# Second-step unit maxima moved from the Vector engine to GpSimd, with the GpSimd rank loop re-interleaved per unit

A Trainium2 kernel in raw Bass, reviewed for correctness before it was run.

## The reference

~~~python
import numpy as np
import jax
import jax.numpy as jnp
def _softmax(x, axis=-1):
    return jax.nn.softmax(x, axis=axis)
def _gelu(x):
    return jax.nn.gelu(x, approximate=True)
def _silu(x):
    return jax.nn.silu(x)
def _sigmoid(x):
    return jax.nn.sigmoid(x)
def _layernorm(x, axis=-1, eps=1e-05):
    m = jnp.mean(x, axis=axis, keepdims=True)
    v = jnp.var(x, axis=axis, keepdims=True)
    return (x - m) / jnp.sqrt(v + eps)
def _scatter_add(tgt, idx, src, axis=0):
    return tgt.at[idx].add(src)
def _segment_sum(src, seg, n):
    return jax.ops.segment_sum(src, seg, n)
kernel_name = 'mk_adj_resnorm_d1_adj_r2_8183cb'
def setup_inputs(seed: int=0):
    np.random.seed(seed)
    _w = jnp.asarray
    def _rec_inputs():
        import jax
        import jax.numpy as jnp
        _gk = jax.random.key(seed)
        x = -0.0005207 + 1.001 * jax.random.normal(jax.random.fold_in(_gk, 1), (4096, 128), jnp.float32)
        _w = (1.0 + jnp.arange(4096, dtype=jnp.float32)) ** (-0.5)
        _w = _w / _w.mean()
        _pij = jnp.clip(0.000976562 * _w[:, None] * _w[None, :], 0.0, 1.0)
        _a = jax.random.uniform(jax.random.fold_in(_gk, 2), (4096, 4096)) < _pij
        _a = jnp.logical_or(_a, jnp.eye(4096, dtype=bool))
        _af = _a.astype(jnp.float32)
        _af = _af * jax.random.uniform(jax.random.fold_in(_gk, 3), (4096, 4096), jnp.float32, 0.05, 1)
        adj = _af
        return (x, adj)
    x, adj = _rec_inputs()
    def _L0_gnn_setup():
        import jax, jax.numpy as jnp
        import numpy as np
        D_IN = 128
        D_ATTN = 64
        STEPS = 2
        TOP_P = 0.9
        TAU = 1.0
        LN_EPS = 1e-05
        N_NODES = 4096
        def _top_p_attention(X, W1, W2, W3):
            q = X @ W1.T @ W2.T
            k = X @ W3.T
            logits = q @ k.T / TAU
            probs = jax.nn.softmax(logits, axis=-1)
            idx = jnp.argsort(-probs, axis=-1)
            sp = jnp.take_along_axis(probs, idx, axis=-1)
            cs = jnp.cumsum(sp, axis=-1)
            keep_sorted = cs - sp < TOP_P
            rows = jnp.arange(probs.shape[0])[:, None]
            mask = jnp.zeros(probs.shape, dtype=bool).at[rows, idx].set(keep_sorted)
            A = probs * mask
            return A / jnp.maximum(A.sum(-1, keepdims=True), 1e-12)
        key = jax.random.key(seed)
        ks = jax.random.split(key, 8)
        N, d, da, steps = (N_NODES, D_IN, D_ATTN, STEPS)
        X = jax.random.normal(ks[0], (N, d), dtype=jnp.float32)
        S = jax.random.uniform(ks[1], (N, N), dtype=jnp.float32)
        W1 = jax.random.normal(ks[2], (da, d), dtype=jnp.float32) / np.sqrt(d)
        W2 = jax.random.normal(ks[3], (da, da), dtype=jnp.float32) / np.sqrt(da)
        W3 = jax.random.normal(ks[4], (da, d), dtype=jnp.float32) / np.sqrt(d)
        U1 = jax.random.normal(ks[5], (steps, d, d), dtype=jnp.float32) / np.sqrt(d)
        U2 = jax.random.normal(ks[6], (steps, d, d), dtype=jnp.float32) / np.sqrt(d)
        ln_g = jnp.ones((d,), dtype=jnp.float32)
        ln_b = jnp.zeros((d,), dtype=jnp.float32)
        return {'X': X, 'S': S, 'W1': W1, 'W2': W2, 'W3': W3, 'U1': U1, 'U2': U2, 'ln_g': ln_g, 'ln_b': ln_b}
    _L0_gnn_all = _L0_gnn_setup()
    _L0_gnn_in = {k: v for k, v in _L0_gnn_all.items() if k in ('W1', 'W2', 'W3', 'U1', 'U2', 'ln_g', 'ln_b')}
    del _L0_gnn_all
    return {'x': x, 'adj': adj, 'L0_gnn_W1': _L0_gnn_in['W1'], 'L0_gnn_W2': _L0_gnn_in['W2'], 'L0_gnn_W3': _L0_gnn_in['W3'], 'L0_gnn_U1': _L0_gnn_in['U1'], 'L0_gnn_U2': _L0_gnn_in['U2'], 'L0_gnn_ln_g': _L0_gnn_in['ln_g'], 'L0_gnn_ln_b': _L0_gnn_in['ln_b']}
def reference(x, adj, L0_gnn_W1, L0_gnn_W2, L0_gnn_W3, L0_gnn_U1, L0_gnn_U2, L0_gnn_ln_g, L0_gnn_ln_b):
    import jax
    import jax.numpy as jnp
    def _L0_gnn_ref(X, S, W1, W2, W3, U1, U2, ln_g, ln_b):
        import jax, jax.numpy as jnp
        import numpy as np
        D_IN = 128
        D_ATTN = 64
        STEPS = 2
        TOP_P = 0.9
        TAU = 1.0
        LN_EPS = 1e-05
        N_NODES = 4096
        def _top_p_attention(X, W1, W2, W3):
            q = X @ W1.T @ W2.T
            k = X @ W3.T
            logits = q @ k.T / TAU
            probs = jax.nn.softmax(logits, axis=-1)
            idx = jnp.argsort(-probs, axis=-1)
            sp = jnp.take_along_axis(probs, idx, axis=-1)
            cs = jnp.cumsum(sp, axis=-1)
            keep_sorted = cs - sp < TOP_P
            rows = jnp.arange(probs.shape[0])[:, None]
            mask = jnp.zeros(probs.shape, dtype=bool).at[rows, idx].set(keep_sorted)
            A = probs * mask
            return A / jnp.maximum(A.sum(-1, keepdims=True), 1e-12)
        N = X.shape[0]
        R = S + jnp.eye(N, dtype=X.dtype)
        R = R / R.sum(-1, keepdims=True)
        Z = jnp.zeros_like(X)
        Xf = X
        Xa = X
        for n in range(STEPS):
            A = _top_p_attention(Xa, W1, W2, W3)
            Xf = R @ Xf
            Xa = A @ Xa
            Z = Z + Xf @ U1[n].T + Xa @ U2[n].T
        h = X + Z
        mu = h.mean(-1, keepdims=True)
        var = jnp.mean((h - mu) ** 2, axis=-1, keepdims=True)
        return (h - mu) / jnp.sqrt(var + LN_EPS) * ln_g + ln_b
    x = _layernorm(x + _L0_gnn_ref(x, adj, L0_gnn_W1, L0_gnn_W2, L0_gnn_W3, L0_gnn_U1, L0_gnn_U2, L0_gnn_ln_g, L0_gnn_ln_b), axis=-1)
    return x
_drawn_inputs = setup_inputs
def setup_inputs(seed=0):
    import zlib
    import numpy as np
    out = dict(_drawn_inputs(seed))
    spreads = {'L0_gnn_ln_g': (1.0, 0.2), 'L0_gnn_ln_b': (0.0, 0.1)}
    factors = {}
    for name, (base, spread) in spreads.items():
        noise = np.random.default_rng([zlib.crc32(name.encode()), seed]).standard_normal(out[name].shape)
        drawn = base * np.exp(spread * noise) if base else spread * noise
        out[name] = jnp.asarray(drawn.astype(out[name].dtype))
    for name, factor in factors.items():
        out[name] = (out[name] * factor).astype(out[name].dtype)
    return out
~~~

## The kernel before

This version passed the check below.

Parts that the change does not touch are left out, as marked.

~~~python
import math
from contextlib import ExitStack
import concourse.bass as bass
from concourse import mybir
FP32 = mybir.dt.float32
FP32R = mybir.dt.float32r
BF16 = mybir.dt.bfloat16
INT32 = mybir.dt.int32
ALU = mybir.AluOpType
ACT = mybir.ActivationFunctionType
AX = mybir.AxisListType
def gnn_kernel(
    nc: bass.Bass,
    x: bass.AP,
    xT: bass.AP,
    adj: bass.AP,
    adjT: bass.AP,
    w1: bass.AP,
    w2T: bass.AP,
    w3T: bass.AP,
    u1T: bass.AP,
    u2T: bass.AP,
# ... lines 23 to 25 left out
):
    N, D = x.shape
    DA = w1.shape[0]
    STEPS = u1T.shape[1]
    P = 128
    T = N // P
    BI = adjT.shape[3]
    NB = N // BI
    TB = BI // P
    JT = N // P
    UNIT = 1024
    NU = N // UNIT
    UB = TB * NU
    MU = JT // 2
    CHUNK = 256
    CU = UNIT // CHUNK
    NC8 = NU * CU * 8
    TOPS = [32] + [64] * (STEPS - 1)
    WIDES = [UNIT] + [CHUNK] * (STEPS - 1)
    MOST = max(TOPS)
    RING = 4
    JQ = JT // 8
    PARTS = JT // JQ
    assert JT == 2 * UB
    assert UB % 3 == 1 and NB % 3 == 2
    TOP_P = 0.9
    LN_EPS = 1e-5
    SPAN = 10.75
    assert (1 - TOP_P) / N > 2.0 ** -15.5
    FIRST = 4
    NEXT = 40
    BIAS = 10.0
    FINE = 23
    FLOOR = -20.0
    NONE = 1 << 20
    LOWEST = -1e30
    PAIRS = NB // 2
    SWEEPS = 1 + -(-(N - P * PAIRS) // (P * (PAIRS - 1)))
    LIST = N + (PAIRS - 1) * P
    LAG1 = 3
    HALF = N // 2
    PREP_ROWS, PREP_Q, PREP_LOGITS = 8, 9, 10
    assert SWEEPS * (PAIRS - 1) * P + 2 * P <= LIST and LIST % P == 0
    ctx = ExitStack()
    with ctx:
        def sb(name, shape, dt=FP32):
            return ctx.enter_context(nc.sbuf_tensor(name, shape, dt))
        def pb(name, shape, dt=FP32):
            return ctx.enter_context(nc.psum_tensor(name, shape, dt))
        def sem(name):
            return ctx.enter_context(nc.semaphore(name))
        xa_dram = nc.dram_tensor("xa_dram", [N, D], FP32, kind="Internal").ap()
        list_dram = [nc.dram_tensor(f"list_dram{s}", [LIST, 2], INT32, kind="Internal").ap() for s in range(STEPS)]
        cut_dram = [nc.dram_tensor(f"cut_dram{s}", [N, 1], FP32, kind="Internal").ap() for s in range(STEPS)]
        top_dram = [nc.dram_tensor(f"top_dram{s}", [P * T, 1], FP32, kind="Internal").ap() for s in range(STEPS)]
        ref_dram = nc.dram_tensor("ref_dram", [P * T, 1], FP32, kind="Internal").ap()
        norm_dram = [nc.dram_tensor(f"norm_dram{s}", [P * T, 1], FP32, kind="Internal").ap() for s in range(STEPS)]
# ... lines 83 to 186 left out
        xgs = sb("xgs", [P, 2, D])
        hrefs = sb("hrefs", [P, 2])
        htops = sb("htops", [P, 2])
        hcuts = sb("hcuts", [P, 2])
        hnorms = sb("hnorms", [P, 2])
        hpart = sb("hpart", [P, 2])
        hrun = sb("hrun", [P, NEXT])
        hkeep = sb("hkeep", [P, NEXT])
        parts = sb("parts", [P, TB, 6])
        moments = sb("moments", [P, TB, 2])
        nmean = sb("nmean", [P, TB])
        offset = sb("offset", [P, TB])
        var = sb("var", [P, TB])
        rstd = sb("rstd", [P, TB])
        power = sb("power", [P, TB])
        def mqA(i):
            return mq[:, bass.ds(i % 2, 1), 0, :].rearrange("p o c -> p (o c)")
        def mqB(i, rows):
            return mq[rows, bass.ds(i % 2, 1), 1, :].rearrange("p o c -> p (o c)")
        rowexp = adj_in[:].rearrange("p (h r) a b -> p h (r a b)", h=2)
        natural = adj_in[:].rearrange("p (h r) a b -> p h (r a b)", h=2)
        flowT = z[:].rearrange("p t d -> p (t d)")
        NAT = N // 4
        NAT_LAG = 6
        ZT = TB // 2
        rest_in = ebuf[:, 0:N // UNIT, :].rearrange("p a b -> p (a b)").rearrange("p (k c e) -> p c k e", k=8, c=N // CHUNK)
        spare = xf[:].rearrange("p (a t) d -> p a (t d)", a=N // UNIT)
        part_rest = spare[:, 0:2, :].rearrange("p a b -> p (a b)")
        part_in = part_rest.rearrange("p (k c e) -> p c k e", k=8, c=HALF // CHUNK)
        def raw_unit(n):
            return ebuf[:, n % 3, :]
# ... lines 218 to 222 left out
        psT = pb("psT", [P, TB, D])
        psQ = psT[:].rearrange("p t d -> p (t d)")
        psS = psQ
        z_pair = psT[:].rearrange("p (e w) d -> p e w d", w=2)
        loaded = sem("loaded")
        loaded_first = sem("loaded_first")
        ready = sem("ready")
        pool_c = sem("pool_c")
        met = sem("met")
        chain_p = sem("chain_p")
        w_ps, w_sb = sem("w_ps"), sem("w_sb")
        chain_v = sem("chain_v")
        stats_v = sem("stats_v")
        sorted_v = sem("sorted_v")
        wiped = sem("wiped")
        stored = sem("stored")
        def step_sems(s):
            names = ["k_ps", "k_act", "k_dve"]
            names += ["r_q_ps", "r_q_hi", "r_q_lo", "r_q_hi2", "r_q_lo2", "r_l_ps", "r_exp_done", "r_o_sb"]
            names += ["umax", "adj_used", "self_in"]
            names += ["st_rel", "st_prob", "st_half", "st_ehalf", "st_hard", "st_cut", "st_before", "st_tally", "st_place"]
            names += ["listed", "cut_out", "counted"]
            names += ["h_gid", "h_x", "h_ref", "h_xt", "h_xts", "h_q", "h_qhi", "h_qlo",
                      "h_flag", "h_flags", "h_mid", "h_log", "h_cut", "h_norm", "h_out"]
            names += ["m_q_ps", "m_q_hi", "m_q_lo", "m_o_sb"]
            names += ["norm_in", "cut_in", "cut_used", "masked", "mixed"]
            if s == 0:
                names += ["h_l", "h_exp", "h_done", "m_l_ps", "m_exp_done"]
                names += ["r_n_ps", "r_n_sb", "m_n_ps", "m_y_sb", "m_yt_ps", "m_yt_sb", "xa_out"]
                names += ["sum_act", "sum_dve", "xf_scaled"]
            else:
                names += ["slot_full", "slot_read", "h_read"]
                names += ["r_z_ps", "r_zo_sb", "r_zx_sb", "r_z_sb", "m_z_ps", "m_z_add", "var_sb", "rstd_sb", "centred", "normed", "res_sb"]
            signals = {name: sem(f"{name}{s}") for name in names}
            signals["adj_in"] = [sem(f"adj_in{s}_{k}") for k in range(RING)]
            if s == 0:
                signals["nat_in"] = [sem(f"nat_in_{k}") for k in range(2)]
            return signals
        S = [step_sems(s) for s in range(STEPS)]
        block = ctx.enter_context(nc.Block())
        LOADS_FIRST, LOADS = 5, 5
        def cols(i, w=BI):
            return bass.ds(i * w, w)
        def buffer(k, units):
            return 1 if k == units - 1 and units % 3 == 1 else k % 3
        def user_before(k, units):
            before = [b for b in range(-units, k) if buffer(b % units, units) == buffer(k, units)]
# ... lines 270 to 281 left out
        SLOT = sweep_slots()
        SW, AHEAD = len(SLOT), 2 * NU
        PT = PAIRS - 1
        def prepared_in(p):
            return p + 2 if p < PAIRS - 2 else PT + 1
        def tile_slot(c):
            return (1, 0, 1, 0, 0)[c]
# ... lines 289 to 296 left out
        def _(sp):
# ... lines 298 to 303 left out
            for s in range(STEPS):
                sp.dma_start(list_dram[s].rearrange("(p t) c -> p (t c)", p=P), fresh[:]).then_inc(wiped, 16)
            for s in range(STEPS):
                g = S[s]
                def rank_loads(i, first):
                    for r in range(PARTS):
                        if not (first and r < RING):
                            sp.wait_ge(g["adj_used"], i * PARTS + r - RING + 1)
                        elif s > 0:
                            sp.wait_ge(S[0]["sum_act"], 2 * (T - 1 + r // 2))
                            sp.wait_ge(S[0]["sum_dve"], 2 * (T - 1 + r // 2))
                        sp.dma_start(adj_in[:, r % RING], adjT[i, :, r * JQ:(r + 1) * JQ, :]).then_inc(g["adj_in"][r % RING], 16)
                def rank_store(i):
                    sp.wait_ge(g["st_cut"], i + 1)
# ... lines 318 to 391 left out
        def _(pool):
# ... lines 393 to 412 left out
            link(nc.gpsimd.affine_select(out=before[:], in_=ones[:], compare_op=ALU.is_gt, fill=0.0,
                                         base=0, pattern=[[1, P]], channel_multiplier=-1))
            link(nc.gpsimd.iota(ids[:, :, 0], pattern=[[P, T]], base=0, channel_multiplier=1))
            link(nc.gpsimd.iota(ids[:, :, 1], pattern=[[1, T]], base=0, channel_multiplier=T))
            link(nc.gpsimd.iota(sign[DA:DA + 2, :], pattern=[[0, 1]], base=1, channel_multiplier=-2,
                                allow_small_or_imprecise_dtypes=True))
            link(nc.gpsimd.memset(power[:], -0.5))
            pool.sem_inc(ready, 1)
            for s in range(STEPS):
                g = S[s]
                source = x if s == 0 else xa_dram
                if s == 0:
                    pool.wait_ge(wiped, 16 * STEPS)
                def add_self(i):
                    pool.wait_ge(g["adj_in"][i % RING], (i * (PARTS // RING) + i // RING) * 16 + 16)
                    pool.sem_inc(met, 1)
                    for t in range(TB):
                        square = adj_in[:, i % RING, t, t * P:(t + 1) * P]
                        last = nc.gpsimd.tensor_tensor(square, square, ident[:], ALU.add)
                        last.then_inc(g["self_in"], 1)
                def add_x(i, h):
                    pool.wait_ge(g["r_zo_sb"], 2 * i + h + 1)
                    pool.sem_inc(met, 1)
                    rows = slice(i * TB + h * ZT, i * TB + (h + 1) * ZT)
                    nc.gpsimd.tensor_tensor(t2[:, 0:ZT, :], t2[:, 0:ZT, :], xn[:, rows, :], ALU.add).then_inc(g["r_zx_sb"], 1)
                assert JQ == TB and PARTS == NB
                add_self(0)
                for i in range(NB):
                    if i < RING - 1:
                        add_self(i + 1)
                    if s > 0:
                        add_x(i, 0)
                    if RING - 1 <= i < NB - 1:
                        add_self(i + 1)
                    if s > 0:
                        add_x(i, 1)
                    pool.wait_ge(g["st_place"], i + 1)
                    for t in range(i * TB, (i + 1) * TB):
                        nc.gpsimd.indirect_dma_start(
                            out=list_dram[s], out_offset=bass.IndirectOffsetOnAxis(ap=place[:, t:t + 1], axis=0),
                            in_=ids[:, t, :], in_offset=None,
                            bounds_check=N - 1, oob_is_err=False).then_inc(g["listed"], 16)
                pool.wait_ge(g["listed"], 16 * T)
                if s > 0:
                    pool.wait_ge(S[s - 1]["xa_out"], 16 * NB)
                pool.wait_ge(g["counted"], 1)
                if s == 0:
                    tiles = pool.value_load(count[0:1, 0:1], min_val=1, max_val=T)
                    def gather(n):
                        pool.dma_start(gid[:], list_dram[s][bass.ds(n * P, P), :]).then_inc(g["h_gid"], 16)
                        pool.wait_ge(g["h_gid"], n * 16 + 16)
                        pool.sem_inc(met, 1)
                        for dst, src, at in ((xg, source, 0), (href, cut_dram[s], 0), (htop, top_dram[s], 1)):
                            if dst is href:
                                pool.wait_ge(g["cut_out"], 48 * NB)
                            nc.gpsimd.indirect_dma_start(
                                out=dst[:], out_offset=None, in_=src,
                                in_offset=bass.IndirectOffsetOnAxis(ap=gid[:, at:at + 1], axis=0),
                                bounds_check=N - 1, oob_is_err=False).then_inc(g["h_x"], 16)
                    gather(0)
                    with pool.Fori(0, tiles) as c:
                        pool.wait_ge(g["h_x"], c * 48 + 48)
                        pool.sem_inc(met, 1)
                        link(nc.gpsimd.tensor_copy(gid_out[:], gid[:]))
                        link(nc.gpsimd.tensor_copy(htop_out[:], htop[:]))
# ... lines 478 to 480 left out
                        pool.wait_ge(g["h_exp"], c * NU + NU)
                        pool.sem_inc(met, 1)
                        gather(c + 1)
                        pool.wait_ge(g["h_cut"], c + 1)
                        pool.wait_ge(g["h_norm"], c + 1)
                        pool.wait_ge(g["h_x"], c * 48 + 96)
                        pool.sem_inc(met, 1)
                        nc.gpsimd.indirect_dma_start(
                            out=cut_dram[s], out_offset=bass.IndirectOffsetOnAxis(ap=gid_out[:, 0:1], axis=0),
                            in_=hcut[:], in_offset=None, bounds_check=N - 1, oob_is_err=False).then_inc(g["h_out"], 16)
                        nc.gpsimd.indirect_dma_start(
                            out=norm_dram[s], out_offset=bass.IndirectOffsetOnAxis(ap=gid_out[:, 1:2], axis=0),
                            in_=hnorm[:], in_offset=None, bounds_check=N - 1, oob_is_err=False).then_inc(g["h_out"], 16)
                        pool.wait_ge(g["h_out"], c * 32 + 32)
                    pool.sem_inc(g["h_done"], 1)
                else:
                    sweeps = pool.value_load(count[0:1, 0:1], min_val=1, max_val=SWEEPS)
                    def gather_tile(r, c):
                        st = tile_slot(c)
                        if c >= 2:
                            pool.wait_ge(g["h_out"], r * (PT * 32) + (c if c == PT + 1 else c - 1) * 32)
                        pool.dma_start(gids[:, st, :], list_dram[s][bass.ds(r * (PT * P) + c * P, P), :]).then_inc(g["h_gid"], 16)
                        pool.wait_ge(g["h_gid"], r * (PT * 16) + (c + 1) * 16)
                        pool.sem_inc(met, 1)
                        nc.gpsimd.indirect_dma_start(
                            out=xgs[:, st, :], out_offset=None, in_=source,
                            in_offset=bass.IndirectOffsetOnAxis(ap=gids[:, st, 0:1], axis=0),
                            bounds_check=N - 1, oob_is_err=False).then_inc(g["h_x"], 16)
                        pool.wait_ge(g["cut_out"], 64 * NB)
                        for dst, src in ((hrefs, ref_dram), (htops, top_dram[s])):
                            nc.gpsimd.indirect_dma_start(
                                out=dst[:, st:st + 1], out_offset=None, in_=src,
                                in_offset=bass.IndirectOffsetOnAxis(ap=gids[:, st, 1:2], axis=0),
                                bounds_check=N - 1, oob_is_err=False).then_inc(g["h_ref"], 16)
                    def tile_store(r, c):
                        st = tile_slot(c)
# ... lines 517 to 520 left out
                        nc.gpsimd.indirect_dma_start(
                            out=cut_dram[s], out_offset=bass.IndirectOffsetOnAxis(ap=gids[:, st, 0:1], axis=0),
                            in_=hcuts[:, st:st + 1], in_offset=None, bounds_check=N - 1, oob_is_err=False).then_inc(g["h_out"], 16)
                        nc.gpsimd.indirect_dma_start(
                            out=norm_dram[s], out_offset=bass.IndirectOffsetOnAxis(ap=gids[:, st, 1:2], axis=0),
                            in_=hnorms[:, st:st + 1], in_offset=None, bounds_check=N - 1, oob_is_err=False).then_inc(g["h_out"], 16)
                    chain = [0]
                    def chained(ins):
# ... lines 529 to 563 left out
        def _(pe):
# ... lines 565 to 568 left out
            for s in range(STEPS):
# ... lines 570 to 609 left out
                def rank_block(i, prev, more, turn):
# ... lines 611 to 614 left out
                    def adj_part(j):
                        r = j // JQ
                        if j % JQ == 0:
                            pe.wait_ge(g["adj_in"][r % RING], (i * (PARTS // RING) + r // RING) * 16 + 16)
                            if r == i:
                                pe.wait_ge(g["self_in"], (i + 1) * TB)
# ... lines 621 to 684 left out
                if s == 0:
# ... lines 686 to 747 left out
                    LAG = 2
# ... lines 749 to 758 left out
                else:
# ... lines 760 to 766 left out
                    def tile_logits(r, c, n, bank):
                        if n == 0:
                            pe.wait_ge(g["h_qlo"], r * PT + c + 1)
                        for hb in range(2):
# ... lines 771 to 773 left out
                            last = nc.tensor.matmul(o, hqB[0:DA + 2, :], kB[0:DA + 2, cc:cc + BI], start=False, stop=True)
                        last.then_inc(g["slot_full"], 1)
                    def tile_flag(r, c):
                        pe.wait_ge(g["h_flag"], r * PT + c + 1)
                        nc.tensor.matmul(psS[:, 0:1], ones[:], hflag[:], start=True, stop=True).then_inc(g["h_flags"], 1)
                    def slot_free(r, w):
                        pe.wait_ge(g["slot_read"], r * SW + AHEAD + max(w - 2, 0))
                    def mix_q(r, i):
                        nc.tensor.matmul(psQ, wq[:], xaT[:, cols(i)], start=True, stop=True).then_inc(g["m_q_ps"], 1)
                    def mix_logits(r, i, u):
                        w = SLOT["mix", i * MU + u]
                        slot_free(r, w)
                        for hb in range(2):
# ... lines 787 to 789 left out
                            last = nc.tensor.matmul(o, kB[:, j * P:(j + 1) * P], mqB(i, slice(0, DA + 2)),
                                                    start=False, stop=True)
                        last.then_inc(g["slot_full"], 1)
                    def weigh_unit(r, n):
                        i, u = n // MU, n % MU
# ... lines 795 to 807 left out
                    def sweep_block(r, i):
# ... lines 809 to 811 left out
                        for u in range(MU):
# ... lines 813 to 821 left out
                            if u == 5 and i > 0:
                                if i % 2 == 1 and p < PT:
                                    pe.wait_ge(g["h_read"], r * PT + p + 2)
                                mix_last(r, i - 1)
                            if u == PREP_ROWS and ahead:
# ... lines 827 to 838 left out
                    for n in range(NU):
                        if n >= 3:
                            pe.wait_ge(g["slot_read"], n - 2)
                        tile_logits(0, 0, n, n % 3)
                    tile_rows(0, 1)
                    tile_q(0, 1)
                    for n in range(NU):
                        pe.wait_ge(g["slot_read"], NU + n - 2)
                        tile_logits(0, 1, n, (NU + n) % 3)
                    tile_flag(0, 0)
                    with pe.Fori(0, sweeps) as r:
                        pe.wait_ge(g["h_qlo"], r * PT + 2)
                        pe.wait_ge(g["h_read"], r * PT + 1)
                        mix_q(r, 0)
                        for i in range(NB):
# ... lines 854 to 865 left out
        def _(act):
# ... lines 867 to 869 left out
            for s in range(STEPS):
# ... lines 871 to 880 left out
                def rank_o_copy(i):
                    act.wait_ge(g["adj_used"], i * PARTS + PARTS)
                    nc.scalar.copy(flowT[:, i * BI:(i + 1) * BI] if s == 0 else oT[:], psO[:]).then_inc(g["r_o_sb"], 1)
                def rows_copy(i):
                    act.wait_ge(g["r_n_ps"], i + 1)
# ... lines 886 to 912 left out
                def rank_block(i, prev, more, turn):
                    for t in range(TB):
                        for u in range(NU):
                            k = t * NU + u
                            if prev is not None and k == slot(4, UB):
                                stats_prob(prev)
                            act.wait_ge(g["umax"], i * UB + k + 1)
                            ps = psL[(turn + k) % 3]
                            nc.scalar.activation(ps[:], ps[:], ACT.Exp, bias=umax[:, bass.ds(i * UB + k, 1)],
# ... lines 922 to 999 left out
                else:
# ... lines 1001 to 1007 left out
                    def tile_exp(r, c, n, bank, ready_at):
                        if n == 0:
                            act.wait_ge(g["h_ref"], r * (PT * 32) + (c + 1) * 32)
                        act.wait_ge(g["slot_full"], ready_at)
                        st = tile_slot(c)
                        nc.scalar.activation(rowexp[:, st, n * UNIT:(n + 1) * UNIT], psL[bank][:], ACT.Exp,
                                             bias=hrefs[:, st:st + 1], scale=1.0,
                                             accum_out=hsum[:, st, n:n + 1]).then_inc(g["slot_read"], 1)
                    def tile_cut(r, c):
                        st = tile_slot(c)
# ... lines 1018 to 1022 left out
                    def mix_exp(r, n):
                        w = SLOT["mix", n]
                        act.wait_ge(g["slot_full"], r * SW + AHEAD + w + 1)
                        if n >= 3:
                            act.wait_ge(g["masked"], r * (NB * MU) + n - 2)
                        nc.scalar.activation(raw_unit(n), psL[w % 3][:], ACT.Exp).then_inc(g["slot_read"], 1)
                    def mix_o_copy(r, i):
                        act.wait_ge(g["mixed"], r * (NB * MU) + (i + 1) * MU)
# ... lines 1031 to 1034 left out
                    def centre(r, i, ln):
# ... lines 1036 to 1038 left out
                        for t in range(TB):
                            last = nc.scalar.activation(t1[:, t, :], (yn if ln == 0 else t1)[:, t, :], ACT.Identity,
                                                        bias=offset[:, t:t + 1], scale=rstd[:, t:t + 1])
                        last.then_inc(g["centred"] if ln == 0 else g["res_sb"], 1)
                    def sweep_block(r, i):
                        p, c = i // 2, i // 2 + 2
# ... lines 1045 to 1083 left out
        def _(dve):
# ... lines 1085 to 1090 left out
            def link(ins):
                linked[0] += 1
                ins.then_inc(chain_v, 1)
                dve.wait_ge(chain_v, linked[0])
            def arrived(sem_, value):
                dve.wait_ge(sem_, value)
# ... lines 1097 to 1111 left out
            for s in range(STEPS):
# ... lines 1113 to 1115 left out
                SORTS = 2 * TOP // 8
                WIDE = WIDES[s]
                WU = UNIT // WIDE
                W8 = NU * WU * 8
                for u in range(NU):
                    c = slice(u * UNIT, (u + 1) * UNIT)
                    dve.wait_ge(g["k_act"], u + 1)
                    v.tensor_tensor(kA[DA:P, c], psL[u % 3][DA:P, :], kA[DA:P, c].bitcast(FP32),
                                    ALU.subtract).then_inc(g["k_dve"], 1)
                def bc(ap, n):
                    return ap.unsqueeze(2).to_broadcast([P, TB, n])
                def q_lo(hi, lo, i, first, last):
                    dve.wait_ge(hi, i + 1)
                    c = slice(first * P, last * P)
                    v.tensor_tensor(qB[0:DA, c], psQ[0:DA, c], qA[0:DA, c].bitcast(FP32), ALU.subtract).then_inc(lo, 1)
                STEPS_REL, STEPS_CUT, STEPS_PLACE = 4, 20, 10
                def stats_step(i, n):
# ... lines 1133 to 1135 left out
                    if n < STEPS_REL:
                        ins = rel_step(i, n)
                    elif n < STEPS_REL + STEPS_CUT:
                        ins = cut_step(i, n - STEPS_REL)
                    else:
                        ins = place_step(i, n - STEPS_REL - STEPS_CUT)
                    ins.then_inc(stats_v, 1)
                def stats_over():
                    dve.wait_ge(stats_v, stepped[0])
                def rel_step(i, n):
                    if n == 0:
                        return v.tensor_copy(mx[:], top[:, :, 0])
                    if n == 1:
                        return v.tensor_tensor(rel[:], top[:], bc(mx[:], TOP), ALU.subtract)
                    if n == 2:
                        return v.scalar_tensor_tensor(out=ud[:].rearrange("p (t u) -> p t u", u=NU),
                                                      in0=umax[:, bass.ds(i * UB, UB)].rearrange("p (t u) -> p t u", u=NU),
                                                      scalar=-1.0, in1=bc(mx[:], NU), op0=ALU.mult, op1=ALU.subtract)
                    return v.tensor_tensor(c8r[:], c8[:], mx[:], ALU.subtract)
                def cut_step(i, n):
                    if n == 0:
                        dve.sem_inc(g["st_rel"], 1)
                        dve.wait_ge(g["st_prob"], i + 1)
                        return v.scalar_tensor_tensor(out=ue[:], in0=usum[:, bass.ds(i * UB, UB)], scalar=TOP_P, in1=ue[:],
                                                      op0=ALU.mult, op1=ALU.mult)
                    if n == 1:
                        return v.tensor_reduce(target[:], ue[:].rearrange("p (t u) -> p t u", u=NU), AX.X, ALU.add)
                    if n == 2:
                        return v.tensor_tensor_scan(cum[:].rearrange("p t k -> p (t k)"),
                                                    restart[:].rearrange("p t k -> p (t k)"),
                                                    prob[:].rearrange("p t k -> p (t k)"), 0.0, ALU.mult, ALU.add)
# ... lines 1167 to 1209 left out
                def place_step(i, n):
# ... lines 1211 to 1228 left out
                    if n == 7:
                        return v.tensor_tensor(s4[:], tally[:, 0:TB], s4[:], ALU.add)
                    if n == 8:
                        return v.scalar_tensor_tensor(out=s4[:], in0=hard[:], scalar=-float(NONE), in1=s4[:], op0=ALU.mult, op1=ALU.add)
                    return v.tensor_scalar(place[:, bass.ds(i * TB, TB)], s4[:], float(NONE), None, ALU.add)
                def stats_with(m):
                    m_first, m_place = NU * CU, 12 * CU
                    if m < m_first:
                        return range(0)
                    if m < m_place:
                        m = m - m_first
                        return range(STEPS_REL + min(STEPS_CUT, 3 * m // 4), STEPS_REL + min(STEPS_CUT, 3 * (m + 1) // 4))
                    m = m - m_place
                    return range(STEPS_REL + STEPS_CUT + min(STEPS_PLACE, 3 * m // 2),
                                 STEPS_REL + STEPS_CUT + min(STEPS_PLACE, 3 * (m + 1) // 2))
                def sort_step(t, n):
                    c = cand[:, t % 2, 0:W8]
                    if n > 0:
                        dve.wait_ge(sorted_v, sorting[0])
                    if n == 0:
                        ins = v.tensor_reduce(c8[:, t:t + 1], c.rearrange("p (c e) -> p c e", e=8)[:, :, 7], AX.X, ALU.max)
                    elif n % 2 == 1:
                        ins = v.max(top[:, t, 4 * n - 4:4 * n + 4], c)
                    else:
                        ins = v.match_replace(c, top[:, t, 4 * n - 8:4 * n], c, LOWEST)
                    sorting[0] += 1
                    ins.then_inc(sorted_v, 1)
                def sort_over():
                    dve.wait_ge(sorted_v, sorting[0])
                def rank_block(i, prev, more, turn):
                    fresh_chain()
                    dve.sem_clear(sorted_v)
                    dve.sem_clear(stats_v)
                    sorting[0] = 0
                    stepped[0] = 0
                    for t in range(TB):
                        for u in range(NU):
                            k = t * NU + u
                            arrived(g["r_l_ps"], i * UB + k + 1)
                            at = u * WU * 8
                            def unit_max():
                                dve.wait_ge(chain_v, linked[0])
                                v.tensor_reduce(umax[:, bass.ds(i * UB + k, 1)],
                                                cand[:, t % 2, at:at + WU * 8].rearrange("p (c e) -> p c e", e=8)[:, :, 0],
                                                AX.X, ALU.max, negate=True).then_inc(g["umax"], 1)
                            for c in range(CU):
                                if c < WU:
                                    last = v.max(cand[:, t % 2, at + c * 8:at + c * 8 + 8],
                                                 psL[(turn + k) % 3][:, c * WIDE:(c + 1) * WIDE])
                                if c == WU - 1:
                                    linked[0] += 1
                                    last.then_inc(chain_v, 1)
                                if c == WU:
                                    unit_max()
                                if prev is not None or t > 0:
                                    m = u * CU + c
                                    for n in range(m * SORTS // (NU * CU), (m + 1) * SORTS // (NU * CU)):
                                        sort_step((t - 1) % TB, n)
                                if prev is not None:
                                    for n in stats_with(k * CU + c):
                                        stats_step(prev, n)
                            if WU == CU:
                                unit_max()
                            if s > 0 and prev is not None and k in (slot(5, UB), slot(10, UB)):
                                z_rows(prev, 0 if k == slot(5, UB) else 1)
                            if u == NU - 1:
                                sort_over()
                                if t == 0 and prev is not None:
                                    for n in range(STEPS_REL):
                                        stats_step(prev, n)
                                    stats_over()
                            if prev is not None and k == UB - 3:
                                stats_over()
                                if s > 0 and prev % 2 == 1:
                                    v.tensor_copy(ends[:, prev // 2:prev // 2 + 1], base[:])
                                dve.sem_inc(g["st_place"], 1)
                            if k == UB - 3 and more:
                                q_lo(g["r_q_hi"], g["r_q_lo"], i + 1, 0, TB - 1)
                            if k == 0 and prev is not None:
                                q_lo(g["r_q_hi2"], g["r_q_lo2"], i, TB - 1, TB)
                link(v.memset(qB[DA:DA + 2, :].bitcast(FP32), 0.0))
                q_lo(g["r_q_hi"], g["r_q_lo"], 0, 0, TB - 1)
                q_lo(g["r_q_hi2"], g["r_q_lo2"], 0, TB - 1, TB)
                for i in range(NB):
                    rank_block(i, i - 1 if i > 0 else None, i < NB - 1, i % 3)
                for n in range(SORTS):
                    sort_step(TB - 1, n)
                sort_over()
                dve.sem_clear(stats_v)
                stepped[0] = 0
                for n in range(STEPS_REL + STEPS_CUT + STEPS_PLACE):
                    stats_step(NB - 1, n)
                stats_over()
                dve.sem_inc(g["st_place"], 1)
                if s == 0:
                    link(v.tensor_scalar(s4[:, 0:1], base[:], 0.5 * P - 0.5, 1.0 / P, ALU.add, ALU.mult))
                    link(v.tensor_scalar(count[:], s4[:, 0:1], 1.0, None, ALU.max))
                    link(v.memset(base[:], 0.0))
                else:
                    link(v.tensor_copy(ends[:, PAIRS - 1:PAIRS], base[:]))
                    link(v.tensor_tensor(ends[:], ends[:], allowed[:], ALU.add))
                    link(v.tensor_reduce(s4[:, 0:1], ends[:], AX.X, ALU.max))
# ... lines 1331 to 1333 left out
                if s == 0:
# ... lines 1335 to 1346 left out
                    def bisect(weights, out, target, k, last):
                        above(weights, out)
                        up = factor[k] if last else factor[k + 1]
                        link(v.tensor_scalar(hstep[:], habove[:], target[:], up - up / factor[k], ALU.is_ge, ALU.mult))
                        link(v.scalar_tensor_tensor(out=htry[:], in0=hstep[:], scalar=up / factor[k], in1=htry[:],
# ... lines 1352 to 1519 left out
                else:
# ... lines 1521 to 1661 left out
                    def mask(r, n):
                        dve.wait_ge(g["slot_read"], r * SW + AHEAD + SLOT["mix", n] + 1)
                        if n >= 3:
                            dve.wait_ge(g["mixed"], r * (NB * MU) + n - 2)
# ... lines 1666 to 1706 left out
                    FIRST_PAIR = {k: k for k in range(18)}
                    FIRST_PAIR[19] = 18
                    BEFORE = {21: 0, 22: 1, 26: 2, 28: 3, 29: 4}
                    WITHIN = {0: 5, 1: 6, 2: 7, 3: 8, 4: 9, 5: 10, 6: 11, 10: 12, 12: 13, 13: 14, 16: 15, 17: 16, 18: 17, 19: 18}
# ... lines 1711 to 1759 left out
BI = 512
def kernel(x, adj, L0_gnn_W1, L0_gnn_W2, L0_gnn_W3, L0_gnn_U1, L0_gnn_U2, L0_gnn_ln_g, L0_gnn_ln_b):
# ... lines 1762 to 1780 left out
    for name, a in arrays.items():
        a = np.ascontiguousarray(a)
        sent[f"in_{name}"] = a
        args.append(nc.dram_tensor(f"in_{name}", a.shape, mybir.dt.from_np(a.dtype), kind="ExternalInput").ap())
    result = nc.dram_tensor("out", (n, d), FP32, kind="ExternalOutput").ap()
# ... lines 1786 to 1789 left out
~~~

## The change

In the second step's ranking pass the Vector engine spent one small reduction per 1024-column unit to get the negated maximum that biases the exponential. The change hands that work to GpSimd: the Vector engine signals `topped` after a unit's four chunk maxima, and GpSimd folds them with two `tensor_scalar` instructions into `umax`. GpSimd's other ranking work (self-loop adds, x adds, list scatters) is spread between units so that it does not hold the maxima up. The Vector engine waits on `umax` before it overwrites candidates or reads the maxima.

~~~diff
--- before.py
+++ after.py
@@ -198,8 +198,9 @@
         offset = sb("offset", [P, TB])
         var = sb("var", [P, TB])
         rstd = sb("rstd", [P, TB])
         power = sb("power", [P, TB])
+        pairs = sb("pairs", [P, 2])
         def mqA(i):
             return mq[:, bass.ds(i % 2, 1), 0, :].rearrange("p o c -> p (o c)")
         def mqB(i, rows):
             return mq[rows, bass.ds(i % 2, 1), 1, :].rearrange("p o c -> p (o c)")
@@ -234,8 +235,9 @@
         chain_v = sem("chain_v")
         stats_v = sem("stats_v")
         sorted_v = sem("sorted_v")
         wiped = sem("wiped")
+        paired = sem("paired")
         stored = sem("stored")
         def step_sems(s):
             names = ["k_ps", "k_act", "k_dve"]
             names += ["r_q_ps", "r_q_hi", "r_q_lo", "r_q_hi2", "r_q_lo2", "r_l_ps", "r_exp_done", "r_o_sb"]
@@ -250,9 +252,9 @@
                 names += ["h_l", "h_exp", "h_done", "m_l_ps", "m_exp_done"]
                 names += ["r_n_ps", "r_n_sb", "m_n_ps", "m_y_sb", "m_yt_ps", "m_yt_sb", "xa_out"]
                 names += ["sum_act", "sum_dve", "xf_scaled"]
             else:
-                names += ["slot_full", "slot_read", "h_read"]
+                names += ["slot_full", "slot_read", "h_read", "topped"]
                 names += ["r_z_ps", "r_zo_sb", "r_zx_sb", "r_z_sb", "m_z_ps", "m_z_add", "var_sb", "rstd_sb", "centred", "normed", "res_sb"]
             signals = {name: sem(f"{name}{s}") for name in names}
             signals["adj_in"] = [sem(f"adj_in{s}_{k}") for k in range(RING)]
             if s == 0:
@@ -435,24 +437,55 @@
                     pool.sem_inc(met, 1)
                     rows = slice(i * TB + h * ZT, i * TB + (h + 1) * ZT)
                     nc.gpsimd.tensor_tensor(t2[:, 0:ZT, :], t2[:, 0:ZT, :], xn[:, rows, :], ALU.add).then_inc(g["r_zx_sb"], 1)
                 assert JQ == TB and PARTS == NB
+                def list_row(t):
+                    nc.gpsimd.indirect_dma_start(
+                        out=list_dram[s], out_offset=bass.IndirectOffsetOnAxis(ap=place[:, t:t + 1], axis=0),
+                        in_=ids[:, t, :], in_offset=None,
+                        bounds_check=N - 1, oob_is_err=False).then_inc(g["listed"], 16)
+                def unit_max(i, k):
+                    pool.wait_ge(g["topped"], i * UB + k + 1)
+                    pool.sem_inc(met, 1)
+                    u = k % NU
+                    tops = cand[:, k // NU % 2, u * CU * 8:(u + 1) * CU * 8].rearrange("p (c e) -> p c e", e=8)[:, :, 0]
+                    nc.gpsimd.tensor_scalar(pairs[:, 0:1], tops[:, 0:1], tops[:, 1:2], tops[:, 2:3], ALU.max, ALU.max).then_inc(paired, 1)
+                    pool.wait_ge(paired, i * UB + k + 1)
+                    nc.gpsimd.tensor_scalar(umax[:, i * UB + k:i * UB + k + 1], pairs[:, 0:1], tops[:, 3:4], -1.0,
+                                            ALU.max, ALU.mult).then_inc(g["umax"], 1)
                 add_self(0)
-                for i in range(NB):
-                    if i < RING - 1:
-                        add_self(i + 1)
-                    if s > 0:
-                        add_x(i, 0)
-                    if RING - 1 <= i < NB - 1:
-                        add_self(i + 1)
-                    if s > 0:
-                        add_x(i, 1)
-                    pool.wait_ge(g["st_place"], i + 1)
-                    for t in range(i * TB, (i + 1) * TB):
-                        nc.gpsimd.indirect_dma_start(
-                            out=list_dram[s], out_offset=bass.IndirectOffsetOnAxis(ap=place[:, t:t + 1], axis=0),
-                            in_=ids[:, t, :], in_offset=None,
-                            bounds_check=N - 1, oob_is_err=False).then_inc(g["listed"], 16)
+                if s == 0:
+                    for i in range(NB):
+                        if i < NB - 1:
+                            add_self(i + 1)
+                        pool.wait_ge(g["st_place"], i + 1)
+                        for t in range(i * TB, (i + 1) * TB):
+                            list_row(t)
+                else:
+                    for i in range(NB):
+                        for k in range(UB):
+                            unit_max(i, k)
+                            at = i * UB + k
+                            if at % (UB + 2) == UB and 0 < at // (UB + 2) + 1 < NB:
+                                add_self(at // (UB + 2) + 1)
+                            if i > 0 and k == 4:
+                                add_x(i - 1, 0)
+                            if i > 0 and k == 9:
+                                add_x(i - 1, 1)
+                            if i > 0 and k == UB - 2:
+                                pool.wait_ge(g["st_place"], i)
+                                list_row((i - 1) * TB)
+                            if i > 0 and k == UB - 1:
+                                list_row((i - 1) * TB + 1)
+                            if i > 1 and k < 2:
+                                list_row((i - 2) * TB + 2 + k)
+                    for k in range(2):
+                        list_row((NB - 2) * TB + 2 + k)
+                    pool.wait_ge(g["st_place"], NB)
+                    for t in range((NB - 1) * TB, NB * TB):
+                        list_row(t)
+                    add_x(NB - 1, 0)
+                    add_x(NB - 1, 1)
                 pool.wait_ge(g["listed"], 16 * T)
                 if s > 0:
                     pool.wait_ge(S[s - 1]["xa_out"], 16 * NB)
                 pool.wait_ge(g["counted"], 1)
@@ -1147,8 +1180,10 @@
                         return v.tensor_copy(mx[:], top[:, :, 0])
                     if n == 1:
                         return v.tensor_tensor(rel[:], top[:], bc(mx[:], TOP), ALU.subtract)
                     if n == 2:
+                        if s > 0:
+                            dve.wait_ge(g["umax"], (i + 1) * UB)
                         return v.scalar_tensor_tensor(out=ud[:].rearrange("p (t u) -> p t u", u=NU),
                                                       in0=umax[:, bass.ds(i * UB, UB)].rearrange("p (t u) -> p t u", u=NU),
                                                       scalar=-1.0, in1=bc(mx[:], NU), op0=ALU.mult, op1=ALU.subtract)
                     return v.tensor_tensor(c8r[:], c8[:], mx[:], ALU.subtract)
@@ -1240,12 +1275,14 @@
                         return range(STEPS_REL + min(STEPS_CUT, 3 * m // 4), STEPS_REL + min(STEPS_CUT, 3 * (m + 1) // 4))
                     m = m - m_place
                     return range(STEPS_REL + STEPS_CUT + min(STEPS_PLACE, 3 * m // 2),
                                  STEPS_REL + STEPS_CUT + min(STEPS_PLACE, 3 * (m + 1) // 2))
-                def sort_step(t, n):
+                def sort_step(t, n, maxed):
                     c = cand[:, t % 2, 0:W8]
                     if n > 0:
                         dve.wait_ge(sorted_v, sorting[0])
+                    if n == 2 and s > 0:
+                        dve.wait_ge(g["umax"], maxed)
                     if n == 0:
                         ins = v.tensor_reduce(c8[:, t:t + 1], c.rearrange("p (c e) -> p c e", e=8)[:, :, 7], AX.X, ALU.max)
                     elif n % 2 == 1:
                         ins = v.max(top[:, t, 4 * n - 4:4 * n + 4], c)
@@ -1282,14 +1319,15 @@
                                     unit_max()
                                 if prev is not None or t > 0:
                                     m = u * CU + c
                                     for n in range(m * SORTS // (NU * CU), (m + 1) * SORTS // (NU * CU)):
-                                        sort_step((t - 1) % TB, n)
+                                        sort_step((t - 1) % TB, n, i * UB + t * NU)
                                 if prev is not None:
                                     for n in stats_with(k * CU + c):
                                         stats_step(prev, n)
                             if WU == CU:
-                                unit_max()
+                                dve.wait_ge(chain_v, linked[0])
+                                dve.sem_inc(g["topped"], 1)
                             if s > 0 and prev is not None and k in (slot(5, UB), slot(10, UB)):
                                 z_rows(prev, 0 if k == slot(5, UB) else 1)
                             if u == NU - 1:
                                 sort_over()
@@ -1311,9 +1349,9 @@
                 q_lo(g["r_q_hi2"], g["r_q_lo2"], 0, TB - 1, TB)
                 for i in range(NB):
                     rank_block(i, i - 1 if i > 0 else None, i < NB - 1, i % 3)
                 for n in range(SORTS):
-                    sort_step(TB - 1, n)
+                    sort_step(TB - 1, n, NB * UB)
                 sort_over()
                 dve.sem_clear(stats_v)
                 stepped[0] = 0
                 for n in range(STEPS_REL + STEPS_CUT + STEPS_PLACE):
~~~

## The check

The check is the build for the chip, then a run in the instruction-level simulator with its race detector on. The run must end, and the outputs must be finite and agree with the reference within bounds. The ways it can end:

A. it passes
B. a data race: two accesses to the same memory (SBUF, PSUM or DRAM) that nothing orders, a PSUM bank conflict among them
C. a semaphore race: a wait that different increments can meet, or an increment or clear that is not ordered with a wait and can change what the wait sees
D. deadlock or hang: instructions wait on each other for ever, whether the build finds the cycle, the simulator stops, or the run times out
E. NaN or inf turns up in an output or on the way
F. wrong values: finite, but they differ from the reference by more than the check allows
G. a read of memory that was never written or still holds another tile's data, or an access out of bounds
H. the build refuses the kernel: no space, an operand or instruction that the hardware rules do not allow, or a check of the builder such as low-precision accumulation
I. the chip stops the program with an error

## The review, before the run

Constants: NB=8, TB=4, NU=4, UB=16, CU=4, RING=4, PARTS=8. In step 1, WU=4, W8=128 and SORTS=16.

**cand, Vector write to GpSimd read.** The fourth `v.max` increments `chain_v`. The Vector engine waits for it, then runs `dve.sem_inc(g["topped"], 1)`. The old reduction relied on the same wait to cover the three earlier chunks. The slice `u * CU * 8` equals the writer's `u * WU * 8`, and `k // NU % 2` equals `t % 2`. All 32 values are written. Safe.

**cand, GpSimd read to Vector overwrite.** The first overwrite is `match_replace` at n=2. It now waits `umax >= maxed`. For tile t-1 that is `i * UB + t * NU`, exactly through its fourth unit. At t=0 it is the whole previous block, and after the loop it is `NB * UB`=128. A slot's next `v.max` comes two tiles later, after that wait. Safe.

**umax.** In step 1 only GpSimd increments it, 128 times in order; in step 0 only the Vector engine does, on another semaphore. ACT's bias read waits on it. `rel_step` n=2 now waits `(i + 1) * UB`. Step 0's accesses are ordered before through the Vector engine and `topped`. The value is max of four, times -1, as before.

**pairs.** The read after write is held by `paired`. The next unit writes `pairs[:, 0:1]` after the previous unit's second instruction read it, with only program order between them. The Trainium skill's GPSIMD page warns about partitions written by a different core. Here both instructions are [P,1] on the same partitions, so each core sees them in order. This is safe unless the detector demands a semaphore for a same-engine write after read.

**Self-loop adds.** `at % 18 == 16` gives 16, 34, …, 124, so `add_self(1..7)` each run once. Part i of block i falls at unit 18i if PE takes two j per unit, as `JT == 2 * UB` suggests. The add follows unit 18i-2, so PE has issued the logits it depends on. Its load needs `adj_used >= 9i-3`, reached near unit 18i-7. No cycle.

**List scatters.** Rows 0 and 1 of block i-1 go at k=14 and 15, rows 2 and 3 in the next block at k=0 and 1, and blocks 6 and 7 finish after the loop. That is 32 rows, matching `16 * T`. The Vector engine posts `st_place` at k=13 and GpSimd waits after unit 14. `place` has a column per t, so nothing is reused.

**x adds.** This place deserves the least trust. `add_x(i-1, 0)` blocks GpSimd after unit 4 until `r_zo_sb` arrives, and the second half blocks after unit 9. If ACT produces that signal only after the exponential of unit 5 (or 10), it waits for `umax` that GpSimd has not issued, and both hang. The producer is not shown. The Vector engine's `z_rows` sits at slots 5 and 10, and `stats_prob` at ACT's slot 4. A copy at ACT slots up to 4 and 9 fits and does not deadlock. A producer in `z_rows` itself also works: the Vector engine can finish units 5 and 10 with `umax` only through 4 and 9.

**Last block.** `add_x(NB-1, …)` now follows `st_place` 8 and the scatters. The visible Vector code reaches `st_place` with no `z_rows` for block 7, and `psS` shares the bank with `psT`. The statistics therefore have to come first anyway. GpSimd does both adds before waiting on `counted`, which does not appear to need them.

**Build.** The operands are fp32 [P,1] scalars of one dtype in SBUF. A pointer scalar mixed with an immediate already occurs in `bisect` on the Vector engine. There are two more semaphores, roughly 154 in all by the visible names, and 8 more bytes per partition.

**Step 0.** The GpSimd order is unchanged, and `WU=1` keeps the Vector reduction.

A 70%, B 10%, C 2%, D 11%, E 1%, F 2%, G 1%, H 2%, I 1%

Forecast: A

## The result

The version failed with a data race.

~~~text
RaceCondition: Single-core race (core 0)
WRITE(pairs) without proper synchronization with prior op READ(pairs) which is Pool instruction #107, but this WRITE is only synchronized with Pool instructions through #106.
Prior Instruction I-857 :  PL TensorScalarPtr wait:S[paired]>=1 out=[dt.float32@umax_set:[[128, 128], [1, 1]]] in=[dt.float32@pairs_set:[[2, 128], [1, 1]], dt.float32@cand_set+24:[[256, 128], [8, 1]], -1] op0=AluOpType.max reverse0=False op1=AluOpType.mult reverse1=False apply_transpose=False is_tensor_scalar_addr=False is_scalar_tensor_tensor=False is_tensor_tensor_scan=False negate_second_output=False  update:S[umax1]++1
Current Instruction I-860 :  PL TensorScalarPtr out=[dt.float32@pairs_set:[[2, 128], [1, 1]]] in=[dt.float32@cand_set+32:[[256, 128], [8, 1]], dt.float32@cand_set+40:[[256, 128], [8, 1]], dt.float32@cand_set+48:[[256, 128], [8, 1]]] op0=AluOpType.max reverse0=False op1=AluOpType.max reverse1=False apply_transpose=False is_tensor_scalar_addr=False is_scalar_tensor_tensor=False is_tensor_tensor_scan=False negate_second_output=False  update:S[paired]++1
~~~

## The repair

A later version passed the same check. Against the failing version:

~~~diff
--- before.py
+++ after.py
@@ -193,19 +193,19 @@
         hrun = sb("hrun", [P, NEXT])
         hkeep = sb("hkeep", [P, NEXT])
         parts = sb("parts", [P, TB, 6])
         moments = sb("moments", [P, TB, 2])
         nmean = sb("nmean", [P, TB])
         offset = sb("offset", [P, TB])
         var = sb("var", [P, TB])
         rstd = sb("rstd", [P, TB])
         power = sb("power", [P, TB])
-        pairs = sb("pairs", [P, 2])
+        pairs = sb("pairs", [P, NB * UB])
         def mqA(i):
             return mq[:, bass.ds(i % 2, 1), 0, :].rearrange("p o c -> p (o c)")
         def mqB(i, rows):
             return mq[rows, bass.ds(i % 2, 1), 1, :].rearrange("p o c -> p (o c)")
         rowexp = adj_in[:].rearrange("p (h r) a b -> p h (r a b)", h=2)
         natural = adj_in[:].rearrange("p (h r) a b -> p h (r a b)", h=2)
         flowT = z[:].rearrange("p t d -> p (t d)")
         NAT = N // 4
         NAT_LAG = 6
@@ -442,21 +442,21 @@
                     nc.gpsimd.indirect_dma_start(
                         out=list_dram[s], out_offset=bass.IndirectOffsetOnAxis(ap=place[:, t:t + 1], axis=0),
                         in_=ids[:, t, :], in_offset=None,
                         bounds_check=N - 1, oob_is_err=False).then_inc(g["listed"], 16)
                 def unit_max(i, k):
                     pool.wait_ge(g["topped"], i * UB + k + 1)
                     pool.sem_inc(met, 1)
                     u = k % NU
                     tops = cand[:, k // NU % 2, u * CU * 8:(u + 1) * CU * 8].rearrange("p (c e) -> p c e", e=8)[:, :, 0]
-                    nc.gpsimd.tensor_scalar(pairs[:, 0:1], tops[:, 0:1], tops[:, 1:2], tops[:, 2:3], ALU.max, ALU.max).then_inc(paired, 1)
+                    nc.gpsimd.tensor_scalar(pairs[:, i * UB + k:i * UB + k + 1], tops[:, 0:1], tops[:, 1:2], tops[:, 2:3], ALU.max, ALU.max).then_inc(paired, 1)
                     pool.wait_ge(paired, i * UB + k + 1)
-                    nc.gpsimd.tensor_scalar(umax[:, i * UB + k:i * UB + k + 1], pairs[:, 0:1], tops[:, 3:4], -1.0,
+                    nc.gpsimd.tensor_scalar(umax[:, i * UB + k:i * UB + k + 1], pairs[:, i * UB + k:i * UB + k + 1], tops[:, 3:4], -1.0,
                                             ALU.max, ALU.mult).then_inc(g["umax"], 1)
                 add_self(0)
                 if s == 0:
                     for i in range(NB):
                         if i < NB - 1:
                             add_self(i + 1)
                         pool.wait_ge(g["st_place"], i + 1)
                         for t in range(i * TB, (i + 1) * TB):
                             list_row(t)
~~~

## Which parts matter

Each of these was run through the same check:

- only the part of the repair at lines 202 to 202 (from `pairs = sb("pairs", [P, 2])`) of the failing version: failed with a data race, as before
- only the part of the repair at lines 451 to 453 (from `nc.gpsimd.tensor_scalar(pairs[:, 0:1], tops[:, 0:1], tops[:, 1:2], top`) of the failing version: was refused by the build ("IndexError: slice (Some(2), Some(3), None) for dimension 1 is out of range [0, 2] for [128, 2] /   line 1824, in kernel: gnn_kernel(nc, *args, result) /   line 393, in gnn_kernel: @block.gpsimd")

## Why

The fault is one scratch column that every unit reuses. `unit_max` writes `pairs[:, 0:1]` in its first `tensor_scalar` and reads it in the second. The next call writes the same column again, and nothing makes that write wait for the earlier read.

The message gives the trip. The prior instruction waits `S[paired]>=1`, reads `cand_set+24` and writes `umax_set` with no offset. With 8 entries per chunk and 32 per unit, column 24 is the fourth chunk of unit 0, so this is the second instruction of i=0, k=0. The current instruction reads `cand_set+32`, `+40` and `+48`, which are the first three chunks of unit 1. It is the first instruction of i=0, k=1.

Between the two, GpSimd executes `pool.wait_ge(g["topped"], i * UB + k + 1)` for the value 2 and `pool.sem_inc(met, 1)`. No `add_self`, `add_x` or `list_row` falls there, because `at` is 0 and i is 0.

GpSimd's last wait on its own work was `paired >= 1`, which only the first instruction of unit 0 raises. This fits the words "only synchronized with Pool instructions through #106" beside a reader numbered #107. The reader raises `umax`, and GpSimd does not wait on that between the two.

`topped >= 2` does not bring the missing order in by another route. The Vector engine posts it after its own four `v.max` of unit 1. With `prev` None and t equal to 0 it has run no `sort_step`, so it has not waited on `umax` either. Units 0 and 1 use different buffers of `psL[(turn + k) % 3]`, so unit 1's logits need not wait for unit 0's exponential.

The repair gives each unit its own column, `pairs[:, i * UB + k:i * UB + k + 1]`, in a buffer of `NB * UB` = 128 columns. GpSimd's `unit_max` runs only in the second step, once per (i, k), so no column is written twice. The write after read no longer exists, and the one hazard left on `pairs`, write then read, is held by `pool.wait_ge(paired, i * UB + k + 1)`. The check is not silenced: the conflicting access is gone, for 512 bytes per partition.

The part runs show that both pieces are needed. The larger buffer alone failed with the same race, since every unit still used column 0. The new indices alone were refused with an IndexError for slice 2 to 3 of a dimension of 2, which is the third unit's column.

The repair touches nothing else. The `topped` signal, the two new waits on `umax`, and the moved `add_self`, `add_x` and `list_row` calls stand unchanged in a version that passed.

A wait such as `pool.wait_ge(g["umax"], i * UB + k)` before the first `tensor_scalar` should also order the pair at the cost of a stall per unit; not run. Alternating between the two columns already allocated might also serve: before unit k+2 writes, GpSimd has waited for the `paired` increment of unit k+1's first instruction, which follows unit k's reader on the same engine, and the message's "through #106" suggests that such a wait covers the earlier Pool instructions too; not run.

## On a chip

Probably only the checker objects: the Trainium skill's GPSIMD page says each Q7 core serves its own 16 partitions and starts the next instruction once it has finished its share of the last, and both instructions here use the same partitions of one column. That is an inference from the page for a write after a read; no chip run is shown.

## The review in hindsight

The review found the exact pair of accesses: "The next unit writes `pairs[:, 0:1]` after the previous unit's second instruction read it, with only program order between them." It then closed the point with "This is safe unless the detector demands a semaphore for a same-engine write after read", gave B 10% and forecast A. So it named the cause and chose another letter.

The step that went wrong was to answer a question about the race detector with a fact about the Q7 cores. Whether the detector accepts GpSimd program order was left open and then assumed in the kernel's favour.

The code hinted the other way. `unit_max` itself waits on `paired` between two adjacent GpSimd instructions on the same partitions, though for a write then a read, and the GpSimd setup goes through `link`. The missing edge could be read off: `paired` covers the first instruction, `umax` covers the second, and of the two `unit_max` waits only on `paired`.

The larger doubt, a deadlock through `add_x`, got 11%. The repaired version keeps those calls and passes, so that deadlock was not there; where the producer of `r_zo_sb` sits is still not shown.

## What to carry to other kernels

When a scratch buffer is reused on every trip, check the reader of one trip against the writer of the next, even if both run on the same engine: this detector did not accept GpSimd program order as an ordering. For each semaphore the engine waits on, list which instruction raises it; a wait on the first of two instructions says nothing about the second. If the scratch is small, one column per trip removes that write after read without a new wait, provided the allocation grows with the index and no later pass comes back to the same columns; check that the read after the write within a trip keeps its own wait.
